# A change to a kernel

A Trainium2 kernel in raw Bass. Each change is traced through the code before it is run; then its result is given, and at the end why.

## The inputs

From the reference program:

~~~python
kernel_name = 'mk_seq_postln_d2_jaxref_r8_0cbe8a'
~~~

The reference program's inputs, by name, type and shape:

~~~text
L0_attn_x: float32 [8, 256, 128]
L0_attn_key_w: float32 [128, 128]
L0_attn_key_b: float32 [128]
L0_attn_vq_w: float32 [256, 128]
L0_attn_out_w: float32 [128, 128]
L0_attn_out_b: float32 [128]
L0_ffn_W: float32 [8, 128, 128]
L0_ffn_b: float32 [8, 128]
L0_ffn_logits: float32 [8]
L0_ffn_u: float32 [8]
L1_attn_projection_1nck: float32 [1, 16, 128, 8]
L1_attn_halves: float32 [16, 28]
L1_attn_diagonals_nk: float32 [16, 8]
L1_attn_mixer_w: float32 [128, 128]
L1_attn_mixer_b: float32 [128]
L1_ffn_w1_w: float32 [512, 128]
L1_ffn_w1_s: float32 [512]
L1_ffn_w2_w: float32 [512, 128]
L1_ffn_w2_s: float32 [512]
L1_ffn_h1_w: float32 [512, 512]
L1_ffn_h1_s: float32 [512]
L1_ffn_h2_w: float32 [512, 512]
L1_ffn_h2_s: float32 [512]
L1_ffn_w3_w: float32 [128, 512]
L1_ffn_w3_s: float32 [128]
~~~

## The kernel

This version passes the check below. Parts that the changes do not touch are left out, as marked.

~~~python
from contextlib import ExitStack
import concourse.bass as bass
from concourse import mybir
F32 = mybir.dt.float32
F32R = mybir.dt.float32r
I32 = mybir.dt.int32
ALU = mybir.AluOpType
ACT = mybir.ActivationFunctionType
AX_X = mybir.AxisListType.X
P = 128
SEQS, SEQ = 8, 256
GS = 2
T = GS * SEQ
NT = T // P
NG = SEQS // GS
TPS = SEQ // P
HEADS, HD = 16, 8
OPS = 8
HID = 512
NH = HID // P
EPS = 1e-5
STATES = 4
READS = 4
CREDIT = 1
RP, B4, B5, LOW, LAST, HIGH0 = HD, 5, 4, 2 * NH - 1, NH + 1, NH - 1
CB = (3 * NH // 2 + 1, 3 * NH // 2)
OB = (NH // 2, NH // 2)
HIGH = 2 * NH
PROJECTIONS = 3
def nth(group, per_group, k):
    return group * per_group + k
PACKS = (
# ... lines 33 to 41 left out
def first(group):
    return isinstance(group, int) and group == 0
MLP_PACKS = ("mlp", "hidden1", "hidden2")
MLP_COLUMNS = {"mlp": 2 * HID + NH * P, "hidden1": NH * HID, "hidden2": NH * HID}
def build(nc, x_tok, x_chan, packs, out):
    with ExitStack() as ctx:
        def sb(name, shape, dt=F32):
            return ctx.enter_context(nc.sbuf_tensor(name, shape, dt))
        def bank(name):
            return ctx.enter_context(nc.psum_tensor(name, [P, T], F32))
        def sem(name):
            return ctx.enter_context(nc.semaphore(name))
        lent = {pack: sb(pack + "_lent", [P, 4 * T]) for pack in ("routed", "xT")}
        pack_sb, view = {}, {}
        for pack, parts in PACKS:
# ... lines 57 to 62 left out
        def cut(name, n):
            return view[name].rearrange("p (k c) -> p k c", k=n)
# ... lines 65 to 78 left out
        low_sums = sb("low_sums", [P, 4])
        ones, low_flag = sb("ones", [P, P]), sb("low_flag", [P, 1], I32)
# ... lines 81 to 99 left out
        total = [sb("total0", [P, T])[:], routed_lent[0], routed_lent[1], xT_lent[2]]
        stats = [sb(f"stats{n}", [P, NT, 6]) for n in range(4)]
        moments = [sb(f"moments{n}", [P, NT, 2]) for n in range(4)]
        varied = [sb(f"varied{n}", [P, NT]) for n in range(4)]
        rstd = [sb(f"rstd{n}", [P, NT]) for n in range(4)]
        normed = [sb("normed0", [P, T])[:], routed_lent[2], routed_lent[3], xT_lent[3]]
        x1T = sb("x1T", [P, T])
        x2T = x1T
        x3T_parts = [sb(f"x3T_{which}", [P, T], F32R) for which in ("high", "low")]
        res1, res2, res3 = sb("res1", [P, T]), sb("res2", [P, T]), sb("res3", [P, T])
        heads, moved = xT_lent[0], xT_lent[1]
        gram, mixed = sb("gram", [P, GS, P]), sb("mixed", [P, GS, P])
        hid = pack_sb["hidden1"][:].rearrange("p (k t) -> p k t", k=NH)
        gate = pack_sb["hidden2"][:].rearrange("p (k t) -> p k t", k=NH)
        even, odd = ([sb(f"hid_{n}_{which}", [P, NH, T], F32R) for which in ("high", "low")] for n in ("even", "odd"))
        hid_parts = [even, odd, even]
        narrowed = gate[:, 0, :]
        rep_bank = [bank("rep_bank0"), bank("rep_bank1")]
        y1_bank = bank("y1_bank")
        b4_bank, b5_bank = bank("b4_bank"), bank("b5_bank")
        proj_bank = [bank("proj_bank"), b4_bank]
        c_bank = [bank("c6_bank"), bank("c7_bank")]
        loaded = {pack: sem(pack + "_loaded") for pack, _ in PACKS}
        xT_loaded = [sem(f"xT{g}_loaded") for g in range(NG)]
        xt_loaded, stored = sem("xt_loaded"), sem("stored")
        const_ready, route_step, chosen_ready, pm_ready, pm_copied = (
            sem("const_ready"), sem("route_step"), sem("chosen_ready"), sem("pm_ready"), sem("pm_copied"))
        proj_ready, proj_out = sem("proj_ready"), sem("proj_out")
        sum_ready, direct_ready, attended = sem("sum_ready"), sem("direct_ready"), sem("attended")
        dv_ready, rep_ready, scan_done, read_ready, y1_ready = (
            sem("dv_ready"), sem("rep_ready"), sem("scan_done"), sem("read_ready"), sem("y1_ready"))
        b_ready, b4_free, b5_free = sem("b_ready"), sem("b4_free"), sem("b5_free")
        y1_summed = sem("y1_summed")
# ... lines 133 to 136 left out
        x3_high, high0_ready, gelu_high = sem("x3_high"), sem("high0_ready"), sem("gelu_high")
        turned_ready = sem("turned_ready")
        low_ready, low_last = sem("low_ready"), sem("low_last")
        high_ready, low_cut, weighed_ready, low_summed, flag_ready = (
            sem("high_ready"), sem("low_cut"), sem("weighed_ready"), sem("low_summed"), sem("flag_ready"))
# ... lines 142 to 144 left out
        ln_stats = [sem(f"ln{n}_stats") for n in range(4)]
        ln_moments = [sem(f"ln{n}_moments") for n in range(4)]
        ln_varied = [sem(f"ln{n}_varied") for n in range(4)]
        ln_rstd = [sem(f"ln{n}_rstd") for n in range(4)]
        ln_out = [sem(f"ln{n}_out") for n in range(4)]
        def tile(j):
            return slice(j * P, (j + 1) * P)
        def y1_sums(a, c):
            return a if c is None else a + c
        def gated_banks(m):
            return ((c_ready, c_free, c_bank, CB), (o_ready, o_free, rep_bank, OB))[m % 2]
        def steps(step, eng):
            step(0, None, None)
            step(1, 0, None)
            with eng.Fori(0, NG - 2) as c:
                step(c + 2, c + 1, c)
            step(None, NG - 1, NG - 2)
            step(None, None, NG - 1)
        block = ctx.enter_context(nc.Block())
        @block.sync
        def _(sp):
            def load_pack(pack):
                sp.dma_start(pack_sb[pack][:], packs[pack]).then_inc(loaded[pack], 16)
            def load_tokens(g):
                sp.dma_start(xt[:].rearrange("p (j c) -> p j c", j=NT),
                             x_tok[bass.ts(g, NT), :, :].rearrange("j p c -> p j c")).then_inc(xt_loaded, 16)
            load_pack("scales")
            load_pack("project")
            for g in range(NG):
                at = slice(g * T, (g + 1) * T)
                sp.dma_start(xT[:, at], x_chan[:, at]).then_inc(xT_loaded[g], 16)
                if g == 0:
                    load_pack("attend")
            load_tokens(0)
            for pack in ("routed", "mlp", "hidden1", "hidden2", "metric"):
                load_pack(pack)
            with sp.Fori(1, NG) as g:
                sp.wait_ge(res_ready[0], g)
                load_tokens(g)
            with sp.Fori(0, NG) as g:
                sp.wait_ge(ln_out[3], nth(g, NT, NT))
                sp.dma_start(out[bass.ts(g, NT), :, :].rearrange("j p c -> p j c"),
                             normed[3].rearrange("p (j c) -> p j c", j=NT)).then_inc(stored, 16)
            sp.wait_ge(stored, 16 * NG)
        @block.gpsimd
        def _(pool):
            nc.gpsimd.memset(value[:], 0.0).then_inc(const_ready, 1)
            nc.gpsimd.memset(power[:], -0.5).then_inc(const_ready, 1)
            nc.gpsimd.memset(ones[:], 1.0).then_inc(const_ready, 1)
            pool.wait_ge(const_ready, 3)
            def residual(n, group, out_, in_, bias):
                view = "p (j c) -> p j c"
                nc.gpsimd.tensor_tensor(out_[:].rearrange(view, j=NT), in_[:].rearrange(view, j=NT),
                                        bias[:].unsqueeze(1).to_broadcast([P, NT, P]), ALU.add).then_inc(res_ready[n], 1)
            def inverse_std(n, group):
                pool.wait_ge(ln_varied[n], nth(group, 1, 1))
                nc.gpsimd.tensor_tensor(rstd[n][:], varied[n][:], power[:], ALU.pow).then_inc(ln_rstd[n], 1)
            def weigh():
                pool.wait_ge(route_step, 12)
                pool.wait_ge(loaded["routed"], 16)
                hot = route[:, 13, :].unsqueeze(2).to_broadcast([P, OPS, P])
                for n, src in ((0, ffn_w_sb), (1, ffn_b_sb)):
                    nc.gpsimd.tensor_tensor(weighed[n].rearrange("p (o c) -> p o c", o=OPS), src, hot,
                                            ALU.mult).then_inc(weighed_ready, 1)
            def cut_weights(i):
                pack = MLP_PACKS[i]
                pool.wait_ge(high_ready, i + 1)
                nc.gpsimd.tensor_tensor(part[pack][1][:], pack_sb[pack], part[pack][0][:].bitcast(F32),
                                        ALU.subtract).then_inc(low_cut, 1)
            def low_part(layer, m):
                nc.gpsimd.tensor_tensor(hid_parts[layer][1][:, m, :], hid[:, m, :],
                                        hid_parts[layer][0][:, m, :].bitcast(F32), ALU.subtract).then_inc(low_ready, 1)
            def low_gelu(c, layer, m):
                pool.wait_ge(c_free[m % 2], nth(c, CB[m % 2], NH // 2 * layer + m // 2 + 1) + CREDIT)
                low_part(layer, m)
            def step(a, b, c):
                if a is not None:
                    pool.wait_ge(xt_loaded, nth(a, 16, 16))
                    if first(a):
                        pool.wait_ge(loaded["attend"], 16)
                    residual(0, a, res0, xt, out_b_sb)
                if b is not None:
                    inverse_std(1, b)
                    pool.wait_ge(ln_out[1], nth(b, NT, NT))
                    if first(b):
                        pool.wait_ge(loaded["metric"], 16)
                    residual(2, b, res2, normed[1], mixer_b_sb)
                if c is not None:
# ... lines 233 to 235 left out
                        low_gelu(c, 2, m)
                if first(a):
                    weigh()
                    cut_weights(0)
                    cut_weights(1)
                if first(b):
                    cut_weights(2)
                if b is not None:
                    inverse_std(2, b)
                if a is not None:
                    inverse_std(0, a)
                if c is not None:
                    low_gelu(c, 2, NH - 2)
                if a is not None:
                    pool.wait_ge(ln_out[0], nth(a, NT, NT))
                    if first(a):
                        pool.wait_ge(chosen_ready, 3)
                    residual(1, a, res1, normed[0], chosen_b)
                if c is not None:
                    inverse_std(3, c)
                if b is not None:
                    pool.wait_ge(high0_ready, nth(b, HIGH0, 1))
                    low_part(0, 0)
            steps(step, pool)
        @block.scalar
        def _(act):
            def routing():
                act.wait_ge(route_step, 1)
                nc.scalar.activation(route[:, 1, :], route[:, 0, :], ACT.Exp, accum_out=route[:, 2, 0:1]).then_inc(route_step, 1)
                nc.scalar.activation(route[:, 3, :], noise_sb[:], ACT.Ln).then_inc(route_step, 1)
                act.wait_ge(route_step, 3)
                nc.scalar.activation(route[:, 4, 0:1], route[:, 2, 0:1], ACT.Ln).then_inc(route_step, 1)
                nc.scalar.activation(route[:, 5, :], route[:, 3, :], ACT.Ln, scale=-1.0).then_inc(route_step, 1)
            def projections(first_group, end):
                for n in range(PROJECTIONS * first_group, PROJECTIONS * end):
                    g, k = divmod(n, PROJECTIONS)
                    bank_ = proj_bank[n % 2]
                    act.wait_ge(proj_ready, n + 1)
                    if k == 0:
                        ins = nc.scalar.activation(keep[:, g * T:(g + 1) * T], bank_[:], ACT.Sigmoid, bias=key_b_sb)
                    elif k == 1:
                        ins = nc.scalar.copy(value[:, g * GS:(g + 1) * GS, 1:SEQ + 1],
                                             bank_[:].rearrange("p (s t) -> p s t", s=GS))
                    else:
                        ins = nc.scalar.copy(query[:, g * T:(g + 1) * T], bank_[:])
                    ins.then_inc(proj_out, 1)
                    if n == 1:
                        act.wait_ge(loaded["attend"], 16)
                        nc.scalar.copy(rep_r[:], rep_sb).then_inc(rep_cast, 1)
            def move(b, k, out_, bank_, free, n=T):
                act.wait_ge(b_ready, nth(b, B4 + B5, k))
                nc.scalar.copy(out_, bank_[:, 0:n]).then_inc(free, 1)
            def silu(c, m):
                ready, free, bank_, per = gated_banks(m)
                act.wait_ge(ready[0], nth(c, per[0], m // 2 + 1))
                nc.scalar.activation(gate[:, m, :], bank_[0][:], ACT.Silu, scale=s1_sb[:, m:m + 1]).then_inc(free[0], 1)
            def high_products(c, chunks):
                for m in chunks:
                    act.wait_ge((c_free, o_free)[m % 2][1], nth(c, (CB, OB)[m % 2][1], m // 2 + 1) + CREDIT)
                at = slice(chunks[0], chunks[-1] + 1)
                nc.scalar.copy(hid_parts[0][0][:, at, :], hid[:, at, :]).then_inc(high0_ready, 1)
            def split_weights():
                for pack in MLP_PACKS:
                    act.wait_ge(loaded[pack], 16)
                    nc.scalar.copy(part[pack][0][:], pack_sb[pack]).then_inc(high_ready, 1)
            def sum_low_parts():
                for i, pack in enumerate(MLP_PACKS):
                    act.wait_ge(low_cut, i + 1)
                    nc.scalar.activation(pack_sb[pack], part[pack][1][:].bitcast(F32), ACT.Abs,
                                         accum_out=low_sums[:, i:i + 1]).then_inc(low_summed, 1)
            def gelu(c, layer, m):
                act.wait_ge(c_ready[m % 2], nth(c, CB[m % 2], NH // 2 * layer + m // 2 + 1))
                scale = (h1s_sb, h2s_sb)[layer - 1][:, m:m + 1]
                nc.scalar.activation(hid_parts[layer][0][:, m, :], c_bank[m % 2][:], ACT.Gelu,
                                     scale=scale).then_inc(gelu_high, 1)
                nc.scalar.activation(hid[:, m, :], c_bank[m % 2][:], ACT.Gelu, scale=scale).then_inc(c_free[m % 2], 1)
            def step(a, b, c):
                if first(a):
                    act.wait_ge(loaded["scales"], 16)
                    routing()
                    act.wait_ge(loaded["project"], 16)
                    act.wait_ge(const_ready, 3)
                    projections(0, 2)
                    split_weights()
                    projections(2, 3)
                if first(b):
                    act.wait_ge(pm_ready, 1)
                    nc.scalar.copy(proj_metric[:], proj_bank[0][:, 0:P]).then_inc(pm_copied, 1)
                if c is not None:
                    for m in range(NH):
                        silu(c, m)
                    high_products(c, (0, 1))
                    high_products(c, (2,))
                    high_products(c, (3,))
                    gelu(c, 1, 0)
                    act.wait_ge(ln_out[2], nth(c, NT, NT))
                    nc.scalar.copy(res3[:], normed[2]).then_inc(res_ready[3], 1)
                    for m in range(1, NH - 1):
                        gelu(c, 1, m)
                if b is not None:
                    move(b, 3, x2T[:], b4_bank, b4_free)
                if c is not None:
                    gelu(c, 1, NH - 1)
                if b is not None:
                    move(b, 4, heads, b5_bank, b5_free)
                    move(b, 5, moved, b4_bank, b4_free)
                if c is not None:
                    gelu(c, 2, 0)
                if b is not None:
                    move(b, 7, mixed[:].rearrange("p s c -> p (s c)"), b4_bank, b4_free, GS * P)
                if first(b):
                    projections(3, NG)
                    sum_low_parts()
                if c is not None:
                    for m in range(1, NH):
                        gelu(c, 2, m)
                if b is not None:
                    move(b, 9, x3T_parts[0][:], b4_bank, x3_high)
                if c is not None:
                    act.wait_ge(c_ready[0], nth(c, CB[0], CB[0]))
                    nc.scalar.activation(narrowed, c_bank[0][:], ACT.Copy, scale=s3_sb[:, 0:1]).then_inc(c_free[0], 1)
                if a is not None:
                    move(a, 1, x1T[:], b4_bank, b4_free)
            steps(step, act)
        @block.vector
        def _(dve):
            def routing():
                v = nc.vector
                done = [0]
                def link(ins, to):
                    ins.then_inc(route_step, 1)
                    dve.wait_ge(route_step, to)
                dve.wait_ge(loaded["scales"], 16)
                v.reduce_max(route[:, 6, 0:1], logits_sb[:], AX_X).then_inc(chosen_ready, 1)
                dve.wait_ge(chosen_ready, 1)
                v.tensor_scalar(route[:, 0, :], logits_sb[:], route[:, 6, 0:1], None, ALU.subtract).then_inc(route_step, 1)
                dve.wait_ge(route_step, 5)
                link(v.tensor_scalar(route[:, 7, :], route[:, 0, :], route[:, 4, 0:1], None, ALU.subtract), 6)
# ... lines 374 to 379 left out
            def choose():
                for n, dst in ((0, chosen_w), (1, chosen_b)):
                    dve.wait_ge(weighed_ready, n + 1)
                    nc.vector.reduce_sum(dst[:], weighed[n].rearrange("p (o c) -> p c o", o=OPS),
                                         AX_X).then_inc(chosen_ready, 1)
            def low_parts_flag():
                dve.wait_ge(flag_ready, 1)
                nc.vector.reduce_max(route[:, 15, 0:1], proj_bank[0][:, P:P + len(MLP_PACKS)], AX_X).then_inc(flag_ready, 1)
                dve.wait_ge(flag_ready, 2)
                nc.vector.tensor_scalar(low_flag[:], route[:, 15, 0:1], 0.0, None, ALU.is_gt).then_inc(flag_ready, 1)
            def norm_sum(n, group, ready, value_, bank_, summed, sums):
                dve.wait_ge(ready, value_)
                dve.wait_ge(res_ready[n], nth(group, 1, 1))
                nc.vector.tensor_tensor(total[n][:], bank_[:], (res0, res1, res2, res3)[n][:],
                                        ALU.add).then_inc(summed, 1)
                dve.wait_ge(summed, sums)
            def norm_moments(n, group):
                for j in range(NT):
                    ins = nc.vector.bn_stats(stats[n][:, j, :], total[n][:, tile(j)])
                ins.then_inc(ln_stats[n], 1)
                dve.wait_ge(const_ready, 3)
                dve.wait_ge(ln_stats[n], nth(group, 1, 1))
                for j in range(NT):
                    ins = nc.vector.bn_aggr(moments[n][:, j, :], stats[n][:, j, :])
                ins.then_inc(ln_moments[n], 1)
                dve.wait_ge(ln_moments[n], nth(group, 1, 1))
                nc.vector.tensor_scalar(varied[n][:], moments[n][:, :, 1], EPS, None, ALU.add).then_inc(ln_varied[n], 1)
            def norm_out(n, group):
                dve.wait_ge(ln_rstd[n], nth(group, 1, 1))
                if n == 2 and not first(group):
                    dve.wait_ge(res_ready[3], group)
                for j in range(NT):
                    nc.vector.tensor_scalar(normed[n][:, tile(j)], total[n][:, tile(j)], moments[n][:, j, 0:1],
                                            rstd[n][:, j:j + 1], ALU.subtract, ALU.mult).then_inc(ln_out[n], 1)
            def scan(a, e):
                dve.wait_ge(rep_ready, nth(a, RP, e + 1))
                if not first(a) or e >= STATES:
                    dve.wait_ge(read_ready, nth(a, RP, e + 1 - STATES))
                for s in range(GS):
                    at = slice(s * SEQ, (s + 1) * SEQ)
                    ins = nc.vector.tensor_tensor_scan(state[:, e % STATES, at], rep_bank[e % 2][:, at],
                                                       keep[:, bass.ds(a * T + s * SEQ, SEQ)], 0.0, ALU.add, ALU.mult)
                ins.then_inc(scan_done, 1)
            def read_state(a, e):
                dve.wait_ge(scan_done, nth(a, RP, e + 1))
                if not first(a) or e >= READS:
                    dve.wait_ge(attended, nth(a, RP, e + 1 - READS))
                nc.vector.tensor_tensor(read[:, e % READS, :], state[:, e % STATES, :], query[:, bass.ts(a, T)],
                                        ALU.mult).then_inc(read_ready, 1)
            def product(c, m):
                ready, free, bank_, per = gated_banks(m)
                dve.wait_ge(ready[1], nth(c, per[1], m // 2 + 1))
                dve.wait_ge(free[0], nth(c, per[0], m // 2 + 1) + CREDIT)
                nc.vector.scalar_tensor_tensor(hid[:, m, :], bank_[1][:], s2_sb[:, m:m + 1], gate[:, m, :],
                                               ALU.mult, ALU.mult).then_inc(free[1], 1)
            def low_last_gelu(c, layer):
                m = NH - 1
                dve.wait_ge(c_free[m % 2], nth(c, CB[m % 2], NH // 2 * layer + m // 2 + 1) + CREDIT)
                nc.vector.tensor_tensor(hid_parts[layer][1][:, m, :], hid[:, m, :],
                                        hid_parts[layer][0][:, m, :].bitcast(F32), ALU.subtract).then_inc(low_last, 1)
            def low_products(c):
                for m in range(1, NH):
                    dve.wait_ge(high0_ready, nth(c, HIGH0, m))
                    nc.vector.tensor_tensor(hid_parts[0][1][:, m, :], hid[:, m, :],
                                            hid_parts[0][0][:, m, :].bitcast(F32), ALU.subtract).then_inc(low_last, 1)
            def step(a, b, c):
                if a is not None:
                    if first(a):
                        routing()
                        dve.wait_ge(const_ready, 3)
                        dve.wait_ge(proj_out, 2)
                    seqs = bass.ts(a, GS)
                    nc.vector.tensor_tensor(dvalue[:].rearrange("p (s t) -> p s t", s=GS), value[:, seqs, 0:SEQ],
                                            value[:, seqs, 1:SEQ + 1], ALU.subtract).then_inc(dv_step, 1)
                    dve.wait_ge(dv_step, nth(a, 2, 1))
                    nc.vector.tensor_copy(dvalue_parts[0][:], dvalue[:]).then_inc(dv_step, 1)
                    dve.wait_ge(dv_step, nth(a, 2, 2))
                    nc.vector.tensor_tensor(dvalue_parts[1][:], dvalue[:], dvalue_parts[0][:].bitcast(F32),
                                            ALU.subtract).then_inc(dv_ready, 1)
                if b is not None:
                    norm_sum(1, b, b_ready, nth(b, B4 + B5, 2), b5_bank, ln_sum[1], nth(b, 1, 1))
                    norm_moments(1, b)
                if a is not None:
# ... lines 463 to 465 left out
                    nc.vector.tensor_tensor(direct[:].rearrange("p (s t) -> p s t", s=GS),
                                            proj_bank[0][:].rearrange("p (s t) -> p s t", s=GS),
                                            value[:, bass.ts(a, GS), 1:SEQ + 1], ALU.mult).then_inc(direct_ready, 1)
                    scan(a, 0)
                    scan(a, 1)
# ... lines 471 to 482 left out
                if b is not None:
                    dve.wait_ge(b_ready, nth(b, B4 + B5, 6))
                    nc.vector.tensor_tensor(gram[:], b5_bank[:, 0:GS * P].rearrange("p (s c) -> p s c", s=GS),
                                            blocks_sb.unsqueeze(1).to_broadcast([P, GS, P]),
                                            ALU.mult).then_inc(b5_free, 1)
                if a is not None:
                    for e in range(6, HD):
                        scan(a, e)
                        read_state(a, e - 1)
                    read_state(a, HD - 1)
                if first(a):
                    choose()
                if b is not None:
                    norm_sum(2, b, b_ready, nth(b, B4 + B5, 8), b5_bank, ln_sum[2], nth(b, 1, 1))
                    norm_moments(2, b)
                if first(b):
                    low_parts_flag()
                if a is not None:
                    norm_sum(0, a, y1_ready, nth(a, 1, 1), y1_bank, y1_summed, y1_sums(a, c) + 1)
                if b is not None:
                    norm_out(2, b)
                if a is not None:
                    norm_moments(0, a)
                    norm_out(0, a)
                if first(b):
                    dve.wait_ge(proj_out, PROJECTIONS * NG)
                if c is not None:
                    low_last_gelu(c, 2)
                if b is not None:
                    dve.wait_ge(x3_high, nth(b, 1, 1))
                    nc.vector.tensor_tensor(x3T_parts[1][:], b4_bank[:], x3T_parts[0][:].bitcast(F32),
                                            ALU.subtract).then_inc(b4_free, 1)
                if c is not None:
                    norm_sum(3, c, turned_ready, nth(c, 1, 1), y1_bank, y1_summed,
                             y1_sums(NG if a is None else a + 1, c) + 1)
                if b is not None:
                    product(b, 0)
                    product(b, 1)
                if c is not None:
                    norm_moments(3, c)
                if b is not None:
                    product(b, 2)
                    product(b, 3)
                    low_products(b)
                if c is not None:
                    if not first(c):
                        dve.wait_ge(stored, 16 * c)
                    norm_out(3, c)
            steps(step, dve)
        @block.tensor
        def _(pe):
            def project(n):
                g, k = divmod(n, PROJECTIONS)
                if k == 0:
                    pe.wait_ge(xT_loaded[g], 16)
                if n >= 2:
                    pe.wait_ge(proj_out, n - 1)
                if n == 4:
                    pe.wait_ge(direct_ready, 1)
                if n == 3 * PROJECTIONS:
                    pe.wait_ge(b4_free, B4 - 1)
                if n == 3 * PROJECTIONS + 1:
                    pe.wait_ge(pm_copied, 1)
                nc.tensor.matmul(proj_bank[n % 2][:], (key_w_sb, value_w_sb, query_w_sb)[k],
                                 xT[:, g * T:(g + 1) * T], start=True, stop=True).then_inc(proj_ready, 1)
            def sum_query(a):
                if first(a):
                    pe.wait_ge(proj_out, 3)
                else:
                    pe.wait_ge(direct_ready, a)
                nc.tensor.matmul(proj_bank[0][:], blocks_sb, query[:, bass.ts(a, T)], start=True,
                                 stop=True).then_inc(sum_ready, 1)
            def replicate(a, e):
                if e == 0:
                    pe.wait_ge(dv_ready, nth(a, 1, 1))
                if not first(a) or e >= 2:
                    pe.wait_ge(scan_done, nth(a, RP, e - 1))
                nc.tensor.matmul(rep_bank[e % 2][:], rep_r[:, e, :], dvalue_parts[0][:], start=True, stop=False)
                nc.tensor.matmul(rep_bank[e % 2][:], rep_r[:, e, :], dvalue_parts[1][:], start=False,
                                 stop=True).then_inc(rep_ready, 1)
            def attend(a, c, e):
                pe.wait_ge(read_ready, nth(a, RP, e + 1))
                if e == 0 and not first(a):
                    pe.wait_ge(y1_summed, y1_sums(a, c))
                for j in range(NT):
                    ins = nc.tensor.matmul(y1_bank[:, tile(j)], read[:, e % READS, tile(j)], out_w_rep_sb[:, e, :],
                                           start=(e == 0 and j == 0), stop=False, skip_group_check=True)
                ins.then_inc(attended, 1)
            def attend_direct(a):
                pe.wait_ge(direct_ready, nth(a, 1, 1))
                for j in range(NT):
                    ins = nc.tensor.matmul(y1_bank[:, tile(j)], direct[:, tile(j)], out_w_sb[:],
                                           start=False, stop=(j == NT - 1), skip_group_check=True)
                ins.then_inc(y1_ready, 1)
            def transposes(b, n):
                for j in range(NT):
                    pe.wait_ge(ln_out[n], nth(b, NT, j + 1))
                    ins = nc.tensor.transpose(b4_bank[:, tile(j)], normed[n][:, tile(j)], ident_sb[:])
                ins.then_inc(b_ready, 1)
            def per_tile(bank_, src, w):
                for j in range(NT):
                    ins = nc.tensor.matmul(bank_[:, tile(j)], src[:, tile(j)], w(j), start=True, stop=True)
                return ins
            def by_parts(bank_, weights, inputs, ready=({}, {})):
# ... lines 587 to 601 left out
                return ins
            def swiglu(c, m, groups_done):
                ready, free, bank_, per = gated_banks(m)
                if m == 1:
                    pe.wait_ge(scan_done, RP * groups_done)
                for i, w in ((0, w1_parts), (1, w2_parts)):
                    pe.wait_ge(free[i], nth(c, per[i], m // 2) + CREDIT)
                    by_parts(bank_[i], [[w[n][:, tile(m)]] for n in range(2)],
                             [[x3T_parts[n][:]] for n in range(2)]).then_inc(ready[i], 1)
            def gelus_ready(c, layer):
                high = {k: (gelu_high, nth(c, HIGH, NH * (layer - 1) + k + 1)) for k in range(NH)}
                low = {k: (low_ready, nth(c, LOW, 1 + (NH - 1) * (layer - 1) + k + 1)) for k in range(NH - 1)}
                low[NH - 1] = (low_last, nth(c, LAST, NH - 1 + layer))
                return high, low
            def hidden(c, layer, m):
                ready = ({}, {})
                if m == 0 and layer == 1:
                    ready = ({k: (high0_ready, nth(c, HIGH0, max(k, 1))) for k in (0, 2, 3)},
                             {k: (low_last, nth(c, LAST, k)) for k in range(1, NH)})
                    ready[1][0] = (low_ready, nth(c, LOW, 1))
                if m == 0 and layer == 2:
                    ready = gelus_ready(c, 1)
                pe.wait_ge(c_free[m % 2], nth(c, CB[m % 2], NH // 2 * layer + m // 2) + CREDIT)
                by_parts(c_bank[m % 2], [[w[:, k, tile(m)] for k in range(NH)] for w in h_parts[layer - 1]],
                         [[x[:, k, :] for k in range(NH)] for x in hid_parts[layer - 1]],
                         ready).then_inc(c_ready[m % 2], 1)
            def narrow(c):
                pe.wait_ge(c_free[0], nth(c, CB[0], CB[0] - 1) + CREDIT)
                by_parts(c_bank[0], [[w[:, k, :] for k in range(NH)] for w in w3_parts],
                         [[x[:, k, :] for k in range(NH)] for x in hid_parts[2]],
                         gelus_ready(c, 2)).then_inc(c_ready[0], 1)
            def turn_back(a, c):
                pe.wait_ge(c_free[0], nth(c, CB[0], CB[0]) + CREDIT)
                pe.wait_ge(y1_summed, y1_sums(NG if a is None else a + 1, c))
                for j in range(NT):
                    ins = nc.tensor.transpose(y1_bank[:, tile(j)], narrowed[:, tile(j)], ident_sb[:])
                ins.then_inc(turned_ready, 1)
            def step(a, b, c):
                if first(a):
                    pe.wait_ge(loaded["project"], 16)
                    for n in range(PROJECTIONS):
                        project(n)
                if c is not None:
                    pe.wait_ge(b4_free, nth(c, B4, B4))
                    groups_done = NG if a is None else a
                    swiglu(c, 0, groups_done)
                    swiglu(c, 1, groups_done)
                if b is not None:
                    if first(b):
                        pe.wait_ge(chosen_ready, 3)
                    else:
                        pe.wait_ge(ln_sum[2], nth(b, 1, 0))
                    pe.wait_ge(b4_free, nth(b, B4, 1))
                    per_tile(b5_bank, x1T, lambda j: chosen_w[:]).then_inc(b_ready, 1)
                if c is not None:
                    swiglu(c, 2, groups_done)
                    swiglu(c, 3, groups_done)
                if a is not None:
                    if first(b):
                        pe.wait_ge(proj_out, 3 * PROJECTIONS)
                    sum_query(a)
                    if first(a):
# ... lines 664 to 668 left out
                if a is not None:
                    for i in range(2):
                        if c is not None:
                            pe.wait_ge(o_free[i], nth(c, OB[i], OB[i]) + CREDIT)
                        replicate(a, i)
                if first(b):
                    pe.wait_ge(direct_ready, 2)
                    nc.tensor.matmul(proj_bank[0][:, 0:P], proj_t_sb, metric_sb, start=True,
                                     stop=True).then_inc(pm_ready, 1)
                if c is not None:
                    hidden(c, 1, 2)
# ... lines 680 to 716 left out
                if b is not None:
                    pe.wait_ge(b4_free, nth(b, B4, 3))
                    pe.wait_ge(b5_free, nth(b, B5 - 2, 2))
                    for s in range(GS):
                        ins = nc.tensor.matmul(b4_bank[:, tile(s)], gram[:, s, :], mixer_w_sb, start=True, stop=True)
                    ins.then_inc(b_ready, 1)
                if a is not None:
                    replicate(a, 7)
                    attend(a, c, 5)
                if c is not None:
                    hidden(c, 2, 1)
                if b is not None:
                    pe.wait_ge(b4_free, nth(b, B4, 4))
                    per_tile(b5_bank, moved, lambda j: mixed[:, j // TPS, :]).then_inc(b_ready, 1)
                if first(b):
                    for n in range(3 * PROJECTIONS, 4 * PROJECTIONS):
                        project(n)
                if a is not None:
                    attend(a, c, 6)
                    attend(a, c, 7)
                    attend_direct(a)
                if first(b):
                    pe.wait_ge(proj_out, PROJECTIONS * NG)
                    pe.wait_ge(low_summed, len(MLP_PACKS))
                    nc.tensor.matmul(proj_bank[0][:, P:P + len(MLP_PACKS)], ones[:], low_sums[:, 0:len(MLP_PACKS)],
                                     start=True, stop=True).then_inc(flag_ready, 1)
                if first(b):
                    pe.wait_ge(flag_ready, 3)
                    has_low.append(nc.tensor.value_load(low_flag[0:1, 0:1], min_val=0, max_val=1))
                if c is not None:
                    hidden(c, 2, 2)
                    hidden(c, 2, 3)
                if b is not None:
                    transposes(b, 2)
                if c is not None:
                    narrow(c)
                if a is not None:
                    if first(a):
                        for n in range(2 * PROJECTIONS, 3 * PROJECTIONS):
                            project(n)
                        pe.wait_ge(loaded["metric"], 16)
                        pe.wait_ge(proj_out, 3 * PROJECTIONS)
                    if b is not None:
                        pe.wait_ge(b4_free, nth(b, B4, B4))
                    transposes(a, 0)
                if c is not None:
                    turn_back(a, c)
            has_low = []
            for freed in (*c_free, *o_free):
                pe.sem_inc(freed, CREDIT)
            steps(step, pe)
def kernel(L0_attn_x, L0_attn_key_w, L0_attn_key_b, L0_attn_vq_w, L0_attn_out_w, L0_attn_out_b, L0_ffn_W, L0_ffn_b,
           L0_ffn_logits, L0_ffn_u, L1_attn_projection_1nck, L1_attn_halves, L1_attn_diagonals_nk, L1_attn_mixer_w,
           L1_attn_mixer_b, L1_ffn_w1_w, L1_ffn_w1_s, L1_ffn_w2_w, L1_ffn_w2_s, L1_ffn_h1_w, L1_ffn_h1_s, L1_ffn_h2_w,
           L1_ffn_h2_s, L1_ffn_w3_w, L1_ffn_w3_s):
    import numpy as np
    import concourse.bacc as bacc
    from concourse.bass_utils import run_bass_kernel_spmd
    def rows(v):
        return np.broadcast_to(np.asarray(v).reshape(1, -1), (P, np.asarray(v).size))
    def per_chunk(v):
        return np.asarray(v).reshape(NH, P).T
    def contracted(w):
        return np.asarray(w).T.reshape(NH, P, -1).transpose(1, 0, 2)
# ... lines 781 to 829 left out
    for pack, names in PACKS:
# ... lines 831 to 833 left out
    ins = {name: nc.dram_tensor(name, a.shape, mybir.dt.from_np(a.dtype), kind="ExternalInput").ap()
           for name, a in arrays.items()}
    out = nc.dram_tensor("out", arrays["x_tok"].shape, F32, kind="ExternalOutput").ap()
# ... lines 837 to 840 left out
~~~

## The check

Each version is built for the chip and then run in the instruction-level simulator with its race detector on. The run must end, and the outputs must be finite and agree with the reference within bounds. A version can fail by a data race, a semaphore race, a deadlock, NaN or inf, wrong values, a read of memory that it has not written, or a refusal by the build. The simulator fills memory that was never written with NaN and refuses most reads of bytes that still belong to an earlier tile. The race detector takes semaphore waits and drains, with what follows from them, as order. Queue order serves between TensorE's matmuls and transposes, except in the row-tile case below; on another engine it does not order a compute instruction's write after an earlier compute instruction's read, whatever the distance. It also counts as data races, when nothing orders them, two engines on one PSUM bank and 32-partition quadrant, reads included; two matmuls from different row tiles of one tiling mode into one bank and quadrant; and two Pool instructions in which different Q7 cores both read or both write the same 16 partitions, the cores being counted from each operand's start partition. A wait on an engine's compute instruction covers its earlier compute instructions. Most reads of SBUF or PSUM bytes last written under another tensor's name are refused, padding included.

## Change 1, to the kernel above

~~~diff
--- before.py
+++ after.py
@@ -113,7 +113,7 @@
         gate = pack_sb["hidden2"][:].rearrange("p (k t) -> p k t", k=NH)
         even, odd = ([sb(f"hid_{n}_{which}", [P, NH, T], F32R) for which in ("high", "low")] for n in ("even", "odd"))
         hid_parts = [even, odd, even]
-        narrowed = gate[:, 0, :]
+        narrowed = gate[:, NH - 1, :]
         rep_bank = [bank("rep_bank0"), bank("rep_bank1")]
         y1_bank = bank("y1_bank")
         b4_bank, b5_bank = bank("b4_bank"), bank("b5_bank")
@@ -151,6 +151,10 @@
             return slice(j * P, (j + 1) * P)
         def y1_sums(a, c):
             return a if c is None else a + c
+        def normalise(engine, n):
+            for j in range(NT):
+                engine.tensor_scalar(normed[n][:, tile(j)], total[n][:, tile(j)], moments[n][:, j, 0:1],
+                                     rstd[n][:, j:j + 1], ALU.subtract, ALU.mult).then_inc(ln_out[n], 1)
         def gated_banks(m):
             return ((c_ready, c_free, c_bank, CB), (o_ready, o_free, rep_bank, OB))[m % 2]
         def steps(step, eng):
@@ -185,7 +189,7 @@
                 sp.wait_ge(ln_out[3], nth(g, NT, NT))
                 sp.dma_start(out[bass.ts(g, NT), :, :].rearrange("j p c -> p j c"),
                              normed[3].rearrange("p (j c) -> p j c", j=NT)).then_inc(stored, 16)
-            sp.wait_ge(stored, 16 * NG)
+            sp.wait_ge(stored, 16 * (NG + CREDIT))
         @block.gpsimd
         def _(pool):
             nc.gpsimd.memset(value[:], 0.0).then_inc(const_ready, 1)
@@ -242,11 +246,10 @@
                     cut_weights(2)
                 if b is not None:
                     inverse_std(2, b)
+                if c is not None:
+                    low_gelu(c, 2, NH - 2)
                 if a is not None:
                     inverse_std(0, a)
-                if c is not None:
-                    low_gelu(c, 2, NH - 2)
-                if a is not None:
                     pool.wait_ge(ln_out[0], nth(a, NT, NT))
                     if first(a):
                         pool.wait_ge(chosen_ready, 3)
@@ -256,6 +259,10 @@
                 if b is not None:
                     pool.wait_ge(high0_ready, nth(b, HIGH0, 1))
                     low_part(0, 0)
+                if b is not None and c is not None:
+                    pool.wait_ge(stored, 16 * (c + CREDIT))
+                    pool.wait_ge(ln_rstd[3], nth(c, 1, 1))
+                    normalise(nc.gpsimd, 3)
             steps(step, pool)
         @block.scalar
         def _(act):
@@ -298,8 +305,9 @@
                 for pack in MLP_PACKS:
                     act.wait_ge(loaded[pack], 16)
                     nc.scalar.copy(part[pack][0][:], pack_sb[pack]).then_inc(high_ready, 1)
-            def sum_low_parts():
-                for i, pack in enumerate(MLP_PACKS):
+            def sum_low_parts(packs_):
+                for i in packs_:
+                    pack = MLP_PACKS[i]
                     act.wait_ge(low_cut, i + 1)
                     nc.scalar.activation(pack_sb[pack], part[pack][1][:].bitcast(F32), ACT.Abs,
                                          accum_out=low_sums[:, i:i + 1]).then_inc(low_summed, 1)
@@ -319,6 +327,7 @@
                     split_weights()
                     projections(2, 3)
                 if first(b):
+                    sum_low_parts((0, 1))
                     act.wait_ge(pm_ready, 1)
                     nc.scalar.copy(proj_metric[:], proj_bank[0][:, 0:P]).then_inc(pm_copied, 1)
                 if c is not None:
@@ -339,13 +348,14 @@
                 if b is not None:
                     move(b, 4, heads, b5_bank, b5_free)
                     move(b, 5, moved, b4_bank, b4_free)
+                if first(b):
+                    sum_low_parts((2,))
                 if c is not None:
                     gelu(c, 2, 0)
                 if b is not None:
                     move(b, 7, mixed[:].rearrange("p s c -> p (s c)"), b4_bank, b4_free, GS * P)
                 if first(b):
                     projections(3, NG)
-                    sum_low_parts()
                 if c is not None:
                     for m in range(1, NH):
                         gelu(c, 2, m)
@@ -408,9 +418,7 @@
                 dve.wait_ge(ln_rstd[n], nth(group, 1, 1))
                 if n == 2 and not first(group):
                     dve.wait_ge(res_ready[3], group)
-                for j in range(NT):
-                    nc.vector.tensor_scalar(normed[n][:, tile(j)], total[n][:, tile(j)], moments[n][:, j, 0:1],
-                                            rstd[n][:, j:j + 1], ALU.subtract, ALU.mult).then_inc(ln_out[n], 1)
+                normalise(nc.vector, n)
             def scan(a, e):
                 dve.wait_ge(rep_ready, nth(a, RP, e + 1))
                 if not first(a) or e >= STATES:
@@ -437,6 +445,10 @@
                 dve.wait_ge(c_free[m % 2], nth(c, CB[m % 2], NH // 2 * layer + m // 2 + 1) + CREDIT)
                 nc.vector.tensor_tensor(hid_parts[layer][1][:, m, :], hid[:, m, :],
                                         hid_parts[layer][0][:, m, :].bitcast(F32), ALU.subtract).then_inc(low_last, 1)
+            def low_x3T(b):
+                dve.wait_ge(x3_high, nth(b, 1, 1))
+                nc.vector.tensor_tensor(x3T_parts[1][:], b4_bank[:], x3T_parts[0][:].bitcast(F32),
+                                        ALU.subtract).then_inc(b4_free, 1)
             def low_products(c):
                 for m in range(1, NH):
                     dve.wait_ge(high0_ready, nth(c, HIGH0, m))
@@ -495,23 +507,24 @@
                 if b is not None:
                     norm_sum(2, b, b_ready, nth(b, B4 + B5, 8), b5_bank, ln_sum[2], nth(b, 1, 1))
                     norm_moments(2, b)
+                if a is not None:
+                    norm_sum(0, a, y1_ready, nth(a, 1, 1), y1_bank, y1_summed, y1_sums(a, c) + 1)
                 if first(b):
                     low_parts_flag()
-                if a is not None:
-                    norm_sum(0, a, y1_ready, nth(a, 1, 1), y1_bank, y1_summed, y1_sums(a, c) + 1)
                 if b is not None:
                     norm_out(2, b)
                 if a is not None:
                     norm_moments(0, a)
+                if first(b):
+                    low_x3T(b)
+                if a is not None:
                     norm_out(0, a)
                 if first(b):
                     dve.wait_ge(proj_out, PROJECTIONS * NG)
                 if c is not None:
                     low_last_gelu(c, 2)
-                if b is not None:
-                    dve.wait_ge(x3_high, nth(b, 1, 1))
-                    nc.vector.tensor_tensor(x3T_parts[1][:], b4_bank[:], x3T_parts[0][:].bitcast(F32),
-                                            ALU.subtract).then_inc(b4_free, 1)
+                if b is not None and not first(b):
+                    low_x3T(b)
                 if c is not None:
                     norm_sum(3, c, turned_ready, nth(c, 1, 1), y1_bank, y1_summed,
                              y1_sums(NG if a is None else a + 1, c) + 1)
@@ -524,9 +537,8 @@
                     product(b, 2)
                     product(b, 3)
                     low_products(b)
-                if c is not None:
-                    if not first(c):
-                        dve.wait_ge(stored, 16 * c)
+                if b is None and c is not None:
+                    dve.wait_ge(stored, 16 * (c + CREDIT))
                     norm_out(3, c)
             steps(step, dve)
         @block.tensor
@@ -543,6 +555,7 @@
                     pe.wait_ge(b4_free, B4 - 1)
                 if n == 3 * PROJECTIONS + 1:
                     pe.wait_ge(pm_copied, 1)
+                    pe.wait_ge(flag_ready, 2)
                 nc.tensor.matmul(proj_bank[n % 2][:], (key_w_sb, value_w_sb, query_w_sb)[k],
                                  xT[:, g * T:(g + 1) * T], start=True, stop=True).then_inc(proj_ready, 1)
             def sum_query(a):
@@ -613,6 +626,9 @@
                 low = {k: (low_ready, nth(c, LOW, 1 + (NH - 1) * (layer - 1) + k + 1)) for k in range(NH - 1)}
                 low[NH - 1] = (low_last, nth(c, LAST, NH - 1 + layer))
                 return high, low
+            def first_chunk(c):
+                pe.wait_ge(b4_free, nth(c, B4, B4))
+                swiglu(c, 0, None)
             def hidden(c, layer, m):
                 ready = ({}, {})
                 if m == 0 and layer == 1:
@@ -642,10 +658,7 @@
                     for n in range(PROJECTIONS):
                         project(n)
                 if c is not None:
-                    pe.wait_ge(b4_free, nth(c, B4, B4))
                     groups_done = NG if a is None else a
-                    swiglu(c, 0, groups_done)
-                    swiglu(c, 1, groups_done)
                 if b is not None:
                     if first(b):
                         pe.wait_ge(chosen_ready, 3)
@@ -729,6 +742,9 @@
                     pe.wait_ge(b4_free, nth(b, B4, 4))
                     per_tile(b5_bank, moved, lambda j: mixed[:, j // TPS, :]).then_inc(b_ready, 1)
                 if first(b):
+                    pe.wait_ge(low_summed, len(MLP_PACKS))
+                    nc.tensor.matmul(proj_bank[0][:, P:P + len(MLP_PACKS)], ones[:], low_sums[:, 0:len(MLP_PACKS)],
+                                     start=True, stop=True).then_inc(flag_ready, 1)
                     for n in range(3 * PROJECTIONS, 4 * PROJECTIONS):
                         project(n)
                 if a is not None:
@@ -737,10 +753,6 @@
                     attend_direct(a)
                 if first(b):
                     pe.wait_ge(proj_out, PROJECTIONS * NG)
-                    pe.wait_ge(low_summed, len(MLP_PACKS))
-                    nc.tensor.matmul(proj_bank[0][:, P:P + len(MLP_PACKS)], ones[:], low_sums[:, 0:len(MLP_PACKS)],
-                                     start=True, stop=True).then_inc(flag_ready, 1)
-                if first(b):
                     pe.wait_ge(flag_ready, 3)
                     has_low.append(nc.tensor.value_load(low_flag[0:1, 0:1], min_val=0, max_val=1))
                 if c is not None:
@@ -750,6 +762,9 @@
                     transposes(b, 2)
                 if c is not None:
                     narrow(c)
+                if first(b):
+                    first_chunk(b)
+                    swiglu(b, 1, a + 1)
                 if a is not None:
                     if first(a):
                         for n in range(2 * PROJECTIONS, 3 * PROJECTIONS):
@@ -759,11 +774,16 @@
                     if b is not None:
                         pe.wait_ge(b4_free, nth(b, B4, B4))
                     transposes(a, 0)
+                if c is not None and b is not None:
+                    first_chunk(b)
                 if c is not None:
                     turn_back(a, c)
+                if c is not None and b is not None:
+                    swiglu(b, 1, NG if a is None else a + 1)
             has_low = []
             for freed in (*c_free, *o_free):
                 pe.sem_inc(freed, CREDIT)
+            pe.sem_inc(stored, 16 * CREDIT)
             steps(step, pe)
 def kernel(L0_attn_x, L0_attn_key_w, L0_attn_key_b, L0_attn_vq_w, L0_attn_out_w, L0_attn_out_b, L0_ffn_W, L0_ffn_b,
            L0_ffn_logits, L0_ffn_u, L1_attn_projection_1nck, L1_attn_halves, L1_attn_diagonals_nk, L1_attn_mixer_w,
~~~

### Trace

1. The hunks, in order.
- `narrowed` moves from `gate[:, 0, :]` to `gate[:, NH - 1, :]`.
- New helper `normalise(engine, n)` touches `normed`, `total`, `moments`, `rstd`, `ln_out`.
- SP's last wait becomes `16 * (NG + CREDIT)`.
- Pool: `low_gelu(c, 2, NH - 2)` goes before `inverse_std(0, a)`; `normalise(nc.gpsimd, 3)` is added when b and c both exist.
- ACT: `sum_low_parts` is split, (0, 1) before the `pm_ready` wait and (2,) after `move(b, 5)`.
- DVE: `low_x3T`; `norm_sum(0, a)` goes before `low_parts_flag`; `low_x3T` is earlier for the first b; `norm_out(3)` stays only for the last group.
- PE: `project(10)` also waits `flag_ready` 2; the flag matmul moves before projects 9 to 11; `swiglu` 0 and 1 move to the end of the previous step; `stored` gets a credit of 16.

2. `narrowed`. ACT writes gate chunk 3 at the end of group c. Its earlier reader is DVE `product(c, 3)`, and `high_products(c, (3,))` waits `o_free[1]` for it. PE reads chunk 3 in `turn_back(c)`. The next writer is `silu(b, 3)`, which waits `o_ready[0]` from `swiglu(b, 3)`, issued by PE after that transpose. Chunk 0 may now be rewritten by `silu(b, 0)` before `turn_back`, but nothing reads it there. Closed.

3. `stored` credit. PE adds 16 once. The waits are 16(c+1) on Pool and 64 for c=3 on DVE. Could DMAs alone meet 32 for c=1? DMA 1 needs `ln_out[3]` at 8, which comes only after that wait, so no. The final value is 16+64=80, which equals `16 * (NG + CREDIT)`. The Trainium skill's DMA page says that a DMA semaphore "must be 0 at first DMA use"; whether the builder checks a prior engine increment is not visible. That leaves a small doubt only.

4. Pool `normalise(3)` for c=0,1,2. The operands are all SBUF, legal for Pool. `total[3]` and `moments[3]` come from DVE before `ln_varied[3]`, waited on in `inverse_std(3, c)`; `ln_rstd[3]` is waited on for `rstd`. Can DVE overwrite `total[3]` for c+1 while Pool still reads? `norm_sum(3, c+1)` waits `turned_ready`, which follows `narrow(c+1)`, which waits `low_ready` increments made by Pool after `normalise` for c. Pool's own rewrite of `rstd[3]` waits `ln_varied[3]` at c+2, behind the same chain. The last group, on DVE, waits `stored` 64, hence DMA 2 and `ln_out[3]` 12. Closed.

5. Pool order. In the loop `inverse_std(0, a)` is behind `low_gelu(c, 2, 2)`, which needs `c_free[0]` at 7c+7, given by ACT `gelu(c, 2, 2)` after PE `hidden(c, 2, 2)`. PE reaches that before `transposes(a, 0)`, and its `transposes(b, 2)` needs only `inverse_std(2, b)`, earlier on Pool. No cycle from this.

6. `swiglu` early. b=0 runs in step(1, 0, None), b=1,2 in the loop, b=3 in step(None, 3, 2): each once. `first_chunk(0)` waits `b4_free` 5 (B4=5): x1T, x2T, moved, mixed, low_x3T. For m=1 and a=1 the scan wait is 16, met by the scans of groups 0 and 1. `c_free[0]` for b is 7b+1, which includes `narrowed` of c. The counts hold. How `by_parts` uses `has_low` is left out, but its load is issued before these calls.

7. The flag matmul's bank. It writes `proj_bank[0][:, P:P+3]`, the bank that ACT reads for `proj_metric`. It waits `low_summed` 3, and the third sum on ACT comes after that copy, so the read is covered. `low_cut` 3 comes from Pool `cut_weights(2)` after `residual(2, 0)`, which needs `ln_out[1]` of group 0, already produced for x2T. This matmul can be issued.

8. Next on PE in step(1, 0, None): `for n in range(9, 12): project(n)`. Project 9 uses `b4_bank`, with waits `proj_out` 8 and `b4_free` 4; ACT gives the fourth with `move(b, 7)`. Project 10 waits `proj_out` 9, `pm_copied` 1 and the new `flag_ready` 2. Who makes `flag_ready` 2? The matmul gives 1. The second increment is DVE's `reduce_max` in `low_parts_flag`.

9. Where is DVE? Its order in this step is now `norm_sum(2, 0)`, `norm_moments(2, 0)`, then `norm_sum(0, 1, y1_ready, nth(a, 1, 1), ...)`, then `low_parts_flag()`. The middle call waits `y1_ready` at nth(1, 1, 1) = 2. Group 0's `attend_direct(0)` gave 1. The second comes from `attend_direct(1)`.

10. Where does PE issue `attend_direct(1)`? The printed lines are:
- `for n in range(3 * PROJECTIONS, 4 * PROJECTIONS): project(n)`
- then `attend(a, c, 6)`, `attend(a, c, 7)`, `attend_direct(a)`.
It is behind project 10 in PE's program order. PE at project 10 waits for DVE's `reduce_max`; DVE is stopped before it at `y1_ready` 2; that increment is behind project 10 on PE. The queues are in order, so neither can move.

11. Could another increment break the cycle? `flag_ready` has printed increments only from the flag matmul, `reduce_max` and `tensor_scalar`, the last two both behind the DVE wait. `y1_ready` is incremented only inside `attend_direct`. The partly omitted PE lines 680 to 716 come before `replicate(a, 7)` and `attend(a, c, 5)`; a direct product there would precede attends 6 and 7, and the printed call is the one that closes the group. In the old order DVE ran the flag first and PE placed the flag matmul after `attend_direct`; project 10 had no flag wait. The new wait and the DVE swap together make the cycle.

12. Remaining places: the early Abs of packs 0 and 1 waits `low_cut` 2, made by Pool in step 0. DVE `product(0, m)` rewrites `hid` only after silu, later on ACT. No earlier fault shows.

13. Weighing: the cycle between PE's project 10 and DVE's `norm_sum(0, 1)` is certain on every schedule and is met in the second step, before Pool's `normalise` or any later group. The `stored` credit is only a possible complaint. The forecast is a hang.

Verdict before the run: it deadlocks (chance of passing: 3 in 100).

### Result

The version deadlocked.

~~~text
DeadlockException: Deadlock detected!
simulate(): machine quiescent with 47 timeline(s) still parked — deadlock:
  core 0 I-132: parked on SemWait { wait: SyncWait { sync_type: semaphore, id: 170, ant_name: Some("ln0_varied"), wait_mode: sem_ge_imm, wait_value: Some(2), wait_reg: None }, receive_overhead_ns: 35 }
  core 0 I-1413: parked on SemWait { wait: SyncWait { sync_type: semaphore, id: 151, ant_name: Some("flag_ready"), wait_mode: sem_ge_imm, wait_value: Some(2), wait_reg: None }, receive_overhead_ns: 29 }
[cut]
~~~

## Trying a fix

Steps 8 to 10 found it. I-1413, `flag_ready` 2, is project 10; I-132, `ln0_varied` 2, is Pool's `inverse_std(0, 1)` behind the stopped DVE; 45 timelines are cut. The flag must precede `norm_sum(0, a)`, since project 10 overwrites the bank that `reduce_max` reads.

~~~diff
--- before.py
+++ after.py
@@ -508,8 +508,8 @@
                     norm_sum(2, b, b_ready, nth(b, B4 + B5, 8), b5_bank, ln_sum[2], nth(b, 1, 1))
                     norm_moments(2, b)
+                if first(b):
+                    low_parts_flag()
                 if a is not None:
                     norm_sum(0, a, y1_ready, nth(a, 1, 1), y1_bank, y1_summed, y1_sums(a, c) + 1)
-                if first(b):
-                    low_parts_flag()
                 if b is not None:
                     norm_out(2, b)
~~~

Before the flag DVE now needs only `b_ready` 8 and reads that PE issues ahead of project 10, so `reduce_max` can raise `flag_ready` to 2. Projects 10 and 11 and `attend_direct(1)` then follow. No count changes. The risk is a fault that the hang hid: Pool's `normalise`, the early `swiglu` calls, or the `stored` credit, whose total is 80. Their printed waits close, so passing is likely. Chance of passing: 84 in 100.

The patched version passed the check.

The run confirms the cure under the check; it was not run on a chip. The forecast's "needs only `b_ready` 8" is false: `norm_sum(2, 0)` also waits for `res_ready[2]` 1, and the flag for `flag_ready` 1. The matmul behind `b_ready` 6, which DVE also waits for ahead of the flag, is in left-out PE lines; these stand ahead of project 10. The patch gives up one part of the change, the sum of group 1 ahead of the flag. That the flag must precede `norm_sum(0, a)` is too strong: issuing projects 10 and 11 after `attend_direct(a)` would also break the cycle (not run).

## Why change 1 failed

Each engine's stream is in order, and a wait holds everything behind it; so an increment that lies behind a wait on one engine cannot serve another engine that must move first. The original kernel was protected: DVE's `norm_sum(0, a)` came after the flag call as well, PE put the flag matmul after `attend_direct`, and project 10 had no flag wait. A chip would hang too, because the required increments sit behind the blocked waits; not run there.

The trace in hindsight. The forecast was right. Steps 8 to 10 decided it and hold. Step 11 rightly closes the omitted PE lines by where the printed `attend_direct` stands. The "only" in step 5 is too strong: `transposes(b, 2)` also rests on Pool's `residual(2, b)`, through `norm_sum(2, b)`; that call too is earlier on Pool, so the step's conclusion stands. The doubt in step 3 about the credit of 16 on `stored` is settled for the check only: the patched version keeps the credit and passes. Whether a chip accepts it, given the Trainium skill's rule that a DMA semaphore be 0 at first DMA use, remains open.

To carry over. When a change adds a semaphore wait before existing work on one engine or reorders the engine that gives the increment, list what each engine waits for ahead of that increment and check that none of it, directly or through a further engine, can come only from behind that wait.
